# Regrouping the steady-state block loop: all first products before all second products on the tensor engine, with matching new orders on the scalar and vector engines

A Trainium2 kernel in raw Bass, reviewed for correctness before it was run.

## The reference

~~~python
import numpy as np
import jax
import jax.numpy as jnp
def _softmax(x, axis=-1):
    return jax.nn.softmax(x, axis=axis)
def _gelu(x):
    return jax.nn.gelu(x, approximate=True)
def _silu(x):
    return jax.nn.silu(x)
def _sigmoid(x):
    return jax.nn.sigmoid(x)
def _layernorm(x, axis=-1, eps=1e-05):
    m = jnp.mean(x, axis=axis, keepdims=True)
    v = jnp.var(x, axis=axis, keepdims=True)
    return (x - m) / jnp.sqrt(v + eps)
def _scatter_add(tgt, idx, src, axis=0):
    return tgt.at[idx].add(src)
def _segment_sum(src, seg, n):
    return jax.ops.segment_sum(src, seg, n)
kernel_name = 'mk_cond_seq_d1_seqx_r4_e78fef'
def setup_inputs(seed: int=0):
    np.random.seed(seed)
    _w = jnp.asarray
    def _rec_inputs():
        import jax
        import jax.numpy as jnp
        _rk = jax.random.key(seed)
        x = -0.0002928 + 1 * jax.random.normal(jax.random.fold_in(_rk, 1), (32, 64, 256), jnp.float32)
        _lenS = 64 - jax.random.randint(jax.random.fold_in(_rk, 7), (32,), 0, max(1, 64 // 4) + 1, jnp.int32)
        _lenS2 = 64 - jax.random.randint(jax.random.fold_in(_rk, 8), (32,), 0, max(1, 64 // 4) + 1, jnp.int32)
        itok_B_0_7 = jax.random.randint(jax.random.fold_in(_rk, 11), (32,), 0, 8, jnp.int32)
        return (x, itok_B_0_7)
    x, itok_B_0_7 = _rec_inputs()
    def _L0_cond_setup():
        import jax, jax.numpy as jnp
        import numpy as np
        E, H, I = (8, 256, 1024)
        B, S = (4, 256)
        LN_EPS = 1e-12
        key = jax.random.key(seed)
        ks = jax.random.split(key, 8)
        x = jax.random.normal(ks[0], (B, S, H), dtype=jnp.float32)
        expert_idx = jax.random.randint(ks[1], (B,), 0, E, dtype=jnp.int64)
        Wi = jax.random.normal(ks[2], (E, H, I), dtype=jnp.float32) * 0.02
        bi = jnp.zeros((E, I), dtype=jnp.float32)
        Wo = jax.random.normal(ks[3], (E, I, H), dtype=jnp.float32) * 0.02
        bo = jnp.zeros((E, H), dtype=jnp.float32)
        gamma = jnp.ones((E, H), dtype=jnp.float32)
        beta = jnp.zeros((E, H), dtype=jnp.float32)
        return {'input_tensor': x, 'expert_idx': expert_idx, 'Wi': Wi, 'bi': bi, 'Wo': Wo, 'bo': bo, 'gamma': gamma, 'beta': beta}
    _L0_cond_all = _L0_cond_setup()
    _L0_cond_in = {k: v for k, v in _L0_cond_all.items() if k in ('Wi', 'bi', 'Wo', 'bo', 'gamma', 'beta')}
    del _L0_cond_all
    return {'x': x, 'itok_B_0_7': itok_B_0_7, 'L0_cond_Wi': _L0_cond_in['Wi'], 'L0_cond_bi': _L0_cond_in['bi'], 'L0_cond_Wo': _L0_cond_in['Wo'], 'L0_cond_bo': _L0_cond_in['bo'], 'L0_cond_gamma': _L0_cond_in['gamma'], 'L0_cond_beta': _L0_cond_in['beta']}
def reference(x, itok_B_0_7, L0_cond_Wi, L0_cond_bi, L0_cond_Wo, L0_cond_bo, L0_cond_gamma, L0_cond_beta):
    import jax
    import jax.numpy as jnp
    def _L0_cond_ref(input_tensor, expert_idx, Wi, bi, Wo, bo, gamma, beta):
        import jax, jax.numpy as jnp
        import numpy as np
        E, H, I = (8, 256, 1024)
        B, S = (4, 256)
        LN_EPS = 1e-12
        Wi_b = Wi[expert_idx]
        bi_b = bi[expert_idx]
        Wo_b = Wo[expert_idx]
        bo_b = bo[expert_idx]
        g_b = gamma[expert_idx]
        be_b = beta[expert_idx]
        h = jax.nn.gelu(jnp.einsum('bsh,bhi->bsi', input_tensor, Wi_b) + bi_b[:, None, :], approximate=False)
        o = jnp.einsum('bsi,bih->bsh', h, Wo_b) + bo_b[:, None, :]
        r = o + input_tensor
        mu = jnp.mean(r, axis=-1, keepdims=True)
        var = jnp.mean(jnp.square(r - mu), axis=-1, keepdims=True)
        y = (r - mu) * jax.lax.rsqrt(var + LN_EPS)
        return y * g_b[:, None, :] + be_b[:, None, :]
    x = _L0_cond_ref(x, itok_B_0_7, L0_cond_Wi, L0_cond_bi, L0_cond_Wo, L0_cond_bo, L0_cond_gamma, L0_cond_beta)
    return x
_drawn_inputs = setup_inputs
def setup_inputs(seed=0):
    import zlib
    import numpy as np
    out = dict(_drawn_inputs(seed))
    spreads = {'L0_cond_bi': (0.0, 0.1),
     'L0_cond_bo': (0.0, 0.1),
     'L0_cond_gamma': (1.0, 0.2),
     'L0_cond_beta': (0.0, 0.1)}
    factors = {}
    for name, (base, spread) in spreads.items():
        noise = np.random.default_rng([zlib.crc32(name.encode()), seed]).standard_normal(out[name].shape)
        drawn = base * np.exp(spread * noise) if base else spread * noise
        out[name] = jnp.asarray(drawn.astype(out[name].dtype))
    for name, factor in factors.items():
        out[name] = (out[name] * factor).astype(out[name].dtype)
    return out
~~~

## The kernel before

This version passed the check below.

~~~python
from contextlib import ExitStack
import concourse.bass as bass
from concourse import mybir
FP32 = mybir.dt.float32
FP32R = mybir.dt.float32r
I32 = mybir.dt.int32
ALU = mybir.AluOpType
ACT = mybir.ActivationFunctionType
P = 128
LN_EPS = 1e-12
RAW_BANKS = ()
def expert_ffn(nc, xr, xt, idx, wi, wo, par, out):
    B = idx.shape[0]
    S, H = xr.shape[1:]
    E = wi.shape[0]
    IC = wo.shape[2] // H
    HC = H // P
    QUAD = 4
    N = QUAD * S
    MIN_BLOCKS = E
    MAX_BLOCKS = E + (B - 1) // QUAD
    SLOTS = QUAD * MAX_BLOCKS
    FIRST = QUAD * E
    LATER = SLOTS - FIRST
    ROWS = B + SLOTS
    BANKS = IC // 2
    SPLIT = [q for q in range(BANKS) if q not in RAW_BANKS]
    NS = len(SPLIT)
    SPLIT_CHUNKS = 2 * NS
    assert SPLIT == list(range(NS)) and NS >= 2
    WO_PIECES = [(0, IC // 2), (IC // 2, SPLIT_CHUNKS)]
    WARM_UP = (5, 4, 2)
    PIECE = 2048
    WI_RING, WO_RING, PAR_RING, XT_RING, X_RING = 3, 3, 4, 3, 6
    T_EXPERT, T_BLOCKS = SLOTS, SLOTS + MAX_BLOCKS - E
    T_ALL = T_BLOCKS + 1
    FAR = 1024.0
    ctx = ExitStack()
    with ctx:
        def sb(name, shape, dt=FP32):
            return ctx.enter_context(nc.sbuf_tensor(name, shape, dt))
        def pb(name, shape, dt=FP32):
            return ctx.enter_context(nc.psum_tensor(name, shape, dt))
        def sem(name):
            return ctx.enter_context(nc.semaphore(name))
        wi_in = sb("wi_in", [P, WI_RING, IC, HC, P])
        wi_hi = sb("wi_hi", [P, 2, IC, HC, P], FP32R)
        wi_lo = sb("wi_lo", [P, 2, IC, HC, P], FP32R)
        wo_in = sb("wo_in", [P, WO_RING, IC, H])
        wo_r = sb("wo_r", [P, 2, SPLIT_CHUNKS, 2, H], FP32R)
        params = sb("params", [P, PAR_RING, 3 * H + IC])
        xT_in = sb("xT_in", [P, XT_RING, QUAD, HC, S])
        xT_r = sb("xT_r", [P, 2, HC, 2, N], FP32R)
        xs = sb("xs", [P, X_RING, 2, H])
        h_hi = sb("h_hi", [P, 2, SPLIT_CHUNKS, N], FP32R)
        h_lo = sb("h_lo", [P, 2, SPLIT_CHUNKS, N], FP32R)
        h_first = sb("h_first", [P, IC, N])
        h_raw = sb("h_raw", [P, 2, max(1, IC - SPLIT_CHUNKS), N])
        r = sb("r", [P, 2, H])
        centred = sb("centred", [P, 2, H])
        stats = sb("stats", [P, 2, 6])
        meanvar = sb("meanvar", [P, 2, 2])
        total = sb("total", [P, 2])
        less_mean = sb("less_mean", [P, 2])
        squares = sb("squares", [P, H])
        deviation = sb("deviation", [P, 2])
        var_eps = sb("var_eps", [P, 2])
        minus_half = sb("minus_half", [P, 1])
        first_bias = sb("first_bias", [P, 2, IC])
        rstd = sb("rstd", [P, 2])
        warm = sb("warm", [P, P])
        gelu_of_any = sb("gelu_of_any", [P, 1])
        idx_i = sb("idx_i", [B, B + 1], I32)
        key = sb("key", [B, B + 1])
        same = sb("same", [B, B])
        after = sb("after", [B, B])
        before = sb("before", [B, B])
        ones = sb("ones", [B, P])
        rank = sb("rank", [B, 1])
        mine = sb("mine", [B, E, QUAD])
        placed = sb("placed", [B, SLOTS])
        fours = sb("fours", [B, MAX_BLOCKS - E])
        is_lead = sb("is_lead", [B, MAX_BLOCKS - E])
        lead = sb("lead", [B, 1])
        not_later = sb("not_later", [B, 1])
        shift = sb("shift", [B, 1])
        slot_of = sb("slot_of", [B, 1])
        leads_block = sb("leads_block", [B, MAX_BLOCKS - E])
        expert_iota = sb("expert_iota", [B, E, QUAD])
        place_iota = sb("place_iota", [B, E, QUAD])
        slot_iota = sb("slot_iota", [B, LATER])
        sample_less = sb("sample_less", [B, SLOTS])
        table_base = sb("table_base", [1, T_ALL])
        table = sb("table", [1, T_ALL], I32)
        row_base = sb("row_base", [P, SLOTS // 2])
        row_of = sb("row_of", [P, SLOTS // 2], I32)
        preact = pb("preact", [P, BANKS, 512])
        sums_ps = pb("sums_ps", [P, 2, 2, 512])
        tab_ps, later_ps = sums_ps[:, 1, 0, :], sums_ps[:, 1, 1, :]
        idx_loaded = sem("idx_loaded")
        wi_loaded = [sem(f"wi_loaded{i}") for i in range(WI_RING)]
        first_wi_loaded = [[sem(f"first_wi_loaded{t}_{i}") for i in range(2)] for t in range(2)]
        first_wo_loaded = [sem(f"first_wo_loaded{i}") for i in range(2)]
        first_bias_loaded = sem("first_bias_loaded")
        wo_loaded = [sem(f"wo_loaded{i}") for i in range(WO_RING)]
        par_loaded = [sem(f"par_loaded{i}") for i in range(PAR_RING)]
        xT_loaded = [sem(f"xT_loaded{i}") for i in range(XT_RING)]
        x_loaded = [sem(f"x_loaded{i}") for i in range(X_RING)]
        stored = [sem(f"stored{i}") for i in range(X_RING)]
        const_step = sem("const_step")
        fills_done = sem("fills_done")
        sort_step = sem("sort_step")
        ranked = sem("ranked")
        permuted = sem("permuted")
        samples_ready = sem("samples_ready")
        table_ready = sem("table_ready")
        spread = sem("spread")
        rows_ready = sem("rows_ready")
        wi_hi_done = sem("wi_hi_done")
        wi_lo_done = sem("wi_lo_done")
        wo_hi_done = sem("wo_hi_done")
        wo_lo_done = [sem(f"wo_lo_done{i}") for i in range(2)]
        x_hi_done = sem("x_hi_done")
        x_ready = sem("x_ready")
        preact_ready = sem("preact_ready")
        gelu_done = sem("gelu_done")
        h_hi_done = sem("h_hi_done")
        h_lo_done = sem("h_lo_done")
        sums_part = sem("sums_part")
        xs_ready = sem("xs_ready")
        sums_taken = sem("sums_taken")
        stats_done = sem("stats_done")
        mean_done = sem("mean_done")
        deviation_done = sem("deviation_done")
        var_ready = sem("var_ready")
        rstd_ready = sem("rstd_ready")
        centred_done = sem("centred_done")
        y_ready = sem("y_ready")
        block = ctx.enter_context(nc.Block())
        def wi_piece(piece):
            return piece * IC // 2, (piece + 1) * IC // 2
        def wi_count(t, piece):
            return 2 * (t - 1) + piece + 1
        def flat(tile, i, chunks):
            return tile[:, i, chunks[0]:chunks[1], :, :].rearrange("p c k n -> p (c k n)")
        def loads_of(t, ring):
            return 16 * (t // ring + 1)
        def entry(eng, at, hi, lo=0):
            return eng.value_load(table[0:1, at:at + 1], min_val=lo, max_val=hi)
        def samples(eng, t):
            at = QUAD * t
            return nc.values_load_multi_w_load_instructions(
                table[0:1, at:at + QUAD], engines=[eng.engine], min_val=0, max_val=ROWS - 1,
                skip_runtime_bounds_check_because="the sort places rows 0 to ROWS - 1")[1]
        def expert(eng, t):
            if t < E:
                return t
            at = T_EXPERT + t - E
            return nc.values_load(table[0:1, at:at + 1], engines=[eng.engine], min_val=0, max_val=E - 1,
                                  skip_runtime_bounds_check_because="the sort places experts 0 to E - 1")
        def row(which, t):
            return params[:, t % PAR_RING, which * H:(which + 1) * H]
        def x_got(t):
            return xT_in[:, t % XT_RING, :, :, :].rearrange("p j k s -> p k j s")
        def x_part(t, part):
            return xT_r[:, t % 2, :, part, :].rearrange("p k (j s) -> p k j s", j=QUAD)
        def slot(t, j):
            return xs[(j % 2) * S:(j % 2 + 1) * S, t % X_RING, j // 2, :]
        def load_wi(eng, t, e):
            if t == WI_RING:
                eng.wait_ge(preact_ready, BANKS)
            elif t > WI_RING:
                eng.wait_ge(wi_lo_done, wi_count(t - WI_RING, 1))
            eng.dma_start(flat(wi_in, t % WI_RING, (0, IC)),
                          wi[bass.ds(e, 1), :, :].rearrange("o p f -> (o p) f"), max_dma_last_dim=PIECE).then_inc(wi_loaded[t % WI_RING], 16)
        def load_wo(eng, t, e):
            if t > WO_RING:
                for piece in range(2):
                    eng.wait_ge(wo_lo_done[piece], t - WO_RING)
            if t == WO_RING or t > WO_RING and RAW_BANKS:
                eng.wait_ge(sums_part, 4 * (t - WO_RING) + 4)
            eng.dma_start(wo_in[:, t % WO_RING, :, :].rearrange("p c h -> p (c h)"),
                          wo[bass.ds(e, 1), :, :].rearrange("o p f -> (o p) f"), max_dma_last_dim=PIECE).then_inc(wo_loaded[t % WO_RING], 16)
        def load_params(eng, t, e):
            if t >= PAR_RING:
                eng.wait_ge(y_ready, 2 * (t - PAR_RING) + 2)
            eng.dma_start(params[:, t % PAR_RING, :],
                          par[bass.ds(e, 1), :, :].rearrange("o p f -> (o p) f"), max_dma_last_dim=PIECE).then_inc(par_loaded[t % PAR_RING], 16)
        def load_xT(eng, t, slots=range(QUAD)):
            if t == XT_RING:
                eng.wait_ge(preact_ready, BANKS)
            elif t > XT_RING:
                eng.wait_ge(x_ready, t - XT_RING)
            rows = samples(eng, t)
            for j in slots:
                eng.dma_start(xT_in[:, t % XT_RING, j, :, :].rearrange("p k s -> p (k s)"),
                              xt[bass.ds(rows[j], 1), :, :].rearrange("o p f -> (o p) f")).then_inc(
                                  xT_loaded[t % XT_RING], 16)
        def rows_of(t, tile):
            return bass.IndirectOffsetOnAxis(ap=row_of[:, 2 * t + tile:2 * t + tile + 1], axis=0)
        def load_x(pool, t):
            if t >= X_RING:
                pool.wait_ge(stored[t % X_RING], 4 * loads_of(t - X_RING, X_RING))
            for tile in range(2):
                pool.indirect_dma_start(xs[:, t % X_RING, tile, :], None, xr.rearrange("o s h -> (o s) h"),
                                        rows_of(t, tile)).then_inc(x_loaded[t % X_RING], 16)
        def store(eng, t, slots):
            rows = samples(eng, t)
            for j in slots:
                eng.wait_ge(y_ready, 2 * t + j // 2 + 1)
                eng.dma_start(out[bass.ds(rows[j], 1), :, :].rearrange("o s h -> (o s) h"), slot(t, j)).then_inc(
                    stored[t % X_RING], 16)
        def from_block(eng, n, t, iteration, end, jump_first=False):
            if t == MAX_BLOCKS:
                end(t)
            elif t == MIN_BLOCKS or jump_first:
                with eng.If(n > t):
                    iteration(t, t + 1)
                    from_block(eng, n, t + 1, iteration, end, jump_first)
                    eng.nop()
                with eng.Else():
                    end(t)
                    eng.nop()
            else:
                with eng.If(n < t + 1):
                    end(t)
                    eng.nop()
                with eng.Else():
                    iteration(t, t + 1)
                    from_block(eng, n, t + 1, iteration, end, jump_first)
                    eng.nop()
        def with_next(eng, n, t, iteration, end):
            if t + 1 == MAX_BLOCKS:
                iteration(t, False)
                end(t + 1)
            elif t + 1 == MIN_BLOCKS:
                with eng.If(n > t + 1):
                    iteration(t, True)
                    with_next(eng, n, t + 1, iteration, end)
                    eng.nop()
                with eng.Else():
                    iteration(t, False)
                    end(t + 1)
                    eng.nop()
            else:
                with eng.If(n < t + 2):
                    iteration(t, False)
                    end(t + 1)
                    eng.nop()
                with eng.Else():
                    iteration(t, True)
                    with_next(eng, n, t + 1, iteration, end)
                    eng.nop()
        @block.sync
        def _(sp):
            sp.wait_ge(idx_loaded, 16)
            sp.dma_start(first_bias[:, :, :], par[0:2, :, 3 * H:3 * H + IC].rearrange("e p c -> p e c")).then_inc(first_bias_loaded, 16)
            sp.wait_ge(samples_ready, 1)
            load_xT(sp, 0, (0, 1))
            load_xT(sp, 1)
            sp.wait_ge(first_wo_loaded[0], 16)
            load_wi(sp, 2, 2)
            load_xT(sp, 2)
            load_wo(sp, 1, 1)
            load_params(sp, 0, 0)
            load_params(sp, 1, 1)
            load_params(sp, 2, 2)
            load_wo(sp, 2, 2)
            def iteration(t, ahead):
                if ahead:
                    e = expert(sp, t + 2)
                    load_wi(sp, t + 2, e)
                    load_xT(sp, t + 2)
                    load_params(sp, t + 2, e)
                if t >= 2:
                    store(sp, t - 2, (2, 3))
                if t >= 1:
                    store(sp, t - 1, (0, 1))
                if ahead:
                    load_wo(sp, t + 2, e)
            def end(t):
                iteration(t - 2, False)
                iteration(t - 1, False)
                store(sp, t - 2, (2, 3))
                store(sp, t - 1, (0, 1, 2))
                for i in range(X_RING):
                    sp.wait_ge(stored[i], 4 * 16 * len(range(i, t, X_RING)))
            sp.wait_ge(table_ready, 1)
            n = entry(sp, T_BLOCKS, MAX_BLOCKS, MIN_BLOCKS)
            for t in range(1, MIN_BLOCKS - 2):
                iteration(t, True)
            from_block(sp, n, MIN_BLOCKS, lambda t, _: iteration(t - 2, True), end, jump_first=True)
        @block.gpsimd
        def _(pool):
            def iota(tile, pattern, base, channel_multiplier=0):
                nc.gpsimd.iota(tile, pattern, base=base, channel_multiplier=channel_multiplier,
                               allow_small_or_imprecise_dtypes=True).then_inc(const_step, 1)
            pool.wait_ge(fills_done, 1)
            nc.gpsimd.affine_select(out=before[:, :], in_=ones[:, 0:B], compare_op=ALU.is_gt, fill=0.0, base=0,
                                    pattern=[[-1, B]], channel_multiplier=1).then_inc(const_step, 1)
            iota(expert_iota[:, :, :], [[1, E], [0, QUAD]], 0)
            iota(sample_less[:, :], [[-1, SLOTS]], -B, 1)
            iota(place_iota[:, :, :], [[0, E], [1, QUAD]], 0)
            iota(table_base[:, 0:SLOTS], [[1, SLOTS]], B)
            iota(fours[:, :], [[QUAD, MAX_BLOCKS - E]], QUAD)
            iota(slot_iota[:, :], [[1, LATER]], FIRST)
            pool.wait_ge(const_step, 7)
            for half in range(2):
                iota(row_base[half * S:(half + 1) * S, :], [[2 * S, SLOTS // 2]], (B + half) * S, 1)
            def residual(t):
                pool.wait_ge(x_loaded[t % X_RING], 2 * loads_of(t, X_RING))
                pool.wait_ge(par_loaded[t % PAR_RING], loads_of(t, PAR_RING))
                for tile in range(2):
                    nc.gpsimd.tensor_tensor(xs[:, t % X_RING, tile, :], xs[:, t % X_RING, tile, :], row(0, t),
                                            ALU.add).then_inc(xs_ready, 1)
            def root(t, tile, last=False):
                at = 2 * t + tile + 1
                if not last:
                    pool.wait_ge(deviation_done, at)
                    nc.gpsimd.tensor_scalar(var_eps[:, tile:tile + 1], deviation[:, tile:tile + 1], 1.0 / H, LN_EPS,
                                            ALU.mult, ALU.add).then_inc(var_ready, 1)
                pool.wait_ge(var_ready, at)
                nc.gpsimd.tensor_tensor(rstd[:, tile:tile + 1], var_eps[:, tile:tile + 1], minus_half[:, :],
                                        ALU.pow).then_inc(rstd_ready, 1)
            def iteration(t, ahead, has=True):
                if t >= 3:
                    root(t - 2, 1)
                if has:
                    residual(t)
                if t >= 1:
                    root(t - 1, 0)
                if t == 1:
                    root(0, 1)
                if ahead:
                    load_x(pool, t + 2)
            def end(t):
                iteration(t - 2, False)
                iteration(t - 1, False)
                iteration(t, False, has=False)
                root(t - 1, 1, last=True)
            pool.wait_ge(fills_done, 3)
            pool.wait_ge(table_ready, 1)
            n = entry(pool, T_BLOCKS, MAX_BLOCKS, MIN_BLOCKS)
            pool.wait_ge(rows_ready, 2)
            load_x(pool, 0)
            pool.wait_ge(wi_loaded[2], 16)
            load_x(pool, 1)
            for t in range(MIN_BLOCKS - 2):
                iteration(t, True)
            from_block(pool, n, MIN_BLOCKS, lambda t, _: iteration(t - 2, True), end)
        @block.scalar
        def _(act):
            def load_first_wi(t):
                half = IC // 2 * HC * P
                for i in range(2):
                    a, z = wi_piece(i)
                    act.dma_start(flat(wi_in, t, (a, z)), wi[t, :, i * half:(i + 1) * half],
                                  max_dma_last_dim=PIECE).then_inc(first_wi_loaded[t][i], 16)
            act.dma_start(idx_i[:, :], idx).then_inc(idx_loaded, 16)
            load_first_wi(0)
            act.wait_ge(fills_done, 3)
            nc.scalar.activation(gelu_of_any[:, :], minus_half[:, :], ACT.Gelu)
            act.wait_ge(samples_ready, 1)
            load_xT(act, 0, (2, 3))
            for i, (a, z) in enumerate([(0, IC // 2), (IC // 2, IC)]):
                act.dma_start(wo_in[:, 0, a:z, :].rearrange("p c h -> p (c h)"), wo[0, :, a * H:z * H],
                              max_dma_last_dim=PIECE).then_inc(first_wo_loaded[i], 16)
            load_first_wi(1)
            act.wait_ge(table_ready, 1)
            n = entry(act, T_BLOCKS, MAX_BLOCKS, MIN_BLOCKS)
            def wi_high(t, piece):
                if t == 1:
                    act.wait_ge(first_wi_loaded[t][piece], 16)
                else:
                    act.wait_ge(wi_loaded[t % WI_RING], loads_of(t, WI_RING) - (16 if t % WI_RING < 2 else 0))
                if t >= 3:
                    act.wait_ge(preact_ready, BANKS * (t - 2) + BANKS)
                nc.scalar.activation(flat(wi_hi, t % 2, wi_piece(piece)), flat(wi_in, t % WI_RING, wi_piece(piece)),
                                     ACT.Copy).then_inc(wi_hi_done, 1)
            def x_high(t):
                act.wait_ge(xT_loaded[t % XT_RING], 4 * loads_of(t, XT_RING))
                if t >= 3:
                    act.wait_ge(preact_ready, BANKS * (t - 2) + BANKS)
                nc.scalar.activation(x_part(t, 0), x_got(t), ACT.Copy).then_inc(x_hi_done, 1)
            def wo_high(t, piece):
                a, b = WO_PIECES[piece]
                act.wait_ge(wo_loaded[t % WO_RING], loads_of(t, WO_RING) - (16 if t % WO_RING == 0 else 0))
                if t >= 2:
                    act.wait_ge(sums_part, 4 * (t - 2) + 4)
                nc.scalar.activation(wo_r[:, t % 2, a:b, 0, :], wo_in[:, t % WO_RING, a:b, :],
                                     ACT.Copy).then_inc(wo_hi_done, 1)
            def gelu(t, q):
                act.wait_ge(preact_ready, BANKS * t + q + 1)
                if q == 0 and t < 2:
                    act.wait_ge(first_bias_loaded, 16)
                elif q == 0:
                    act.wait_ge(par_loaded[t % PAR_RING], loads_of(t, PAR_RING))
                if q == NS and t >= 2:
                    act.wait_ge(sums_part, 4 * (t - 2) + 4)
                bias = first_bias[:, t, :] if t < 2 else params[:, t % PAR_RING, 3 * H:3 * H + IC]
                for c in (2 * q, 2 * q + 1):
                    pre = preact[:, q, (c % 2) * N:(c % 2 + 1) * N]
                    to = h_first[:, c, :] if t == 0 else pre if q < NS else h_raw[:, t % 2, c - SPLIT_CHUNKS, :]
                    done = nc.scalar.activation(to, pre, ACT.Gelu, bias=bias[:, c:c + 1])
                done.then_inc(gelu_done, 1)
            def h_high(t, q):
                if q >= NS:
                    return
                act.wait_ge(gelu_done, BANKS * t + q + 1)
                if t >= 2:
                    act.wait_ge(sums_part, 4 * (t - 2) + 4)
                nc.scalar.activation(h_hi[:, t % 2, 2 * q:2 * q + 2, :].rearrange("p c n -> p (c n)"), preact[:, q, :],
                                     ACT.Copy).then_inc(h_hi_done, 1)
            def deviations(t, tile):
                at = 2 * t + tile + 1
                act.wait_ge(mean_done, at)
                act.wait_ge(deviation_done, at - 1)
                nc.scalar.activation(squares[:, :], r[:, tile, :], ACT.Square, bias=less_mean[:, tile:tile + 1],
                                     accum_out=deviation[:, tile:tile + 1]).then_inc(deviation_done, 1)
            def iteration(t, has_next):
                if t == 1:
                    wi_high(2, 0)
                    x_high(2)
                    wi_high(2, 1)
                    wo_high(1, 0)
                    wo_high(1, 1)
                    gelu(1, 0)
                    h_high(1, 0)
                    gelu(1, 1)
                    h_high(1, 1)
                    gelu(1, 2)
                    h_high(1, 2)
                    deviations(0, 0)
                    deviations(0, 1)
                    gelu(1, 3)
                    h_high(1, 3)
                    return
                if has_next:
                    wi_high(t + 1, 0)
                if t >= 3:
                    deviations(t - 2, 1)
                gelu(t, 0)
                h_high(t, 0)
                if has_next:
                    x_high(t + 1)
                wo_high(t, 0)
                gelu(t, 1)
                h_high(t, 1)
                if has_next:
                    wi_high(t + 1, 1)
                if t >= 1:
                    deviations(t - 1, 0)
                gelu(t, 2)
                h_high(t, 2)
                wo_high(t, 1)
                gelu(t, 3)
                h_high(t, 3)
            def end(t):
                deviations(t - 2, 1)
                deviations(t - 1, 0)
                store(act, t - 1, (3,))
            for q in range(BANKS):
                gelu(0, q)
            wi_high(1, 0)
            x_high(1)
            wi_high(1, 1)
            for t in range(1, MIN_BLOCKS - 1):
                iteration(t, True)
            with_next(act, n, MIN_BLOCKS - 1, iteration, end)
        @block.vector
        def _(dve):
            steps = [0]
            def chain(ins):
                steps[0] += 1
                ins.then_inc(sort_step, 1)
                dve.wait_ge(sort_step, steps[0])
            nc.vector.memset(ones[:, :], 1.0).then_inc(fills_done, 1)
            nc.vector.memset(warm[:, :], 1.0).then_inc(fills_done, 1)
            nc.vector.memset(minus_half[:, :], -0.5).then_inc(fills_done, 1)
            nc.vector.memset(table_base[:, T_EXPERT:T_BLOCKS], 0.0).then_inc(fills_done, 1)
            nc.vector.memset(table_base[:, T_BLOCKS:T_ALL], float(E)).then_inc(fills_done, 1)
            dve.wait_ge(idx_loaded, 16)
            chain(nc.vector.tensor_copy(key[:, :], idx_i[:, :]))
            own = key[:, B:B + 1]
            dve.wait_ge(const_step, 4)
            nc.vector.scalar_tensor_tensor(same[:, :], key[:, 0:B], own, before[:, :], ALU.is_equal, ALU.mult,
                                           accum_out=rank[:, :])
            chain(nc.vector.scalar_tensor_tensor(mine[:, :, :], expert_iota[:, :, :], own,
                                                 sample_less[:, 0:FIRST].rearrange("b (e r) -> b e r", r=QUAD),
                                                 ALU.is_equal, ALU.mult))
            chain(nc.vector.scalar_tensor_tensor(placed[:, 0:FIRST].rearrange("b (e r) -> b e r", r=QUAD),
                                                 place_iota[:, :, :], rank[:, 0:1], mine[:, :, :], ALU.is_equal, ALU.mult))
            dve.wait_ge(const_step, 7)
            nc.vector.tensor_scalar(is_lead[:, :], fours[:, :], rank[:, 0:1], None, ALU.is_equal, ALU.add,
                                    accum_out=lead[:, :])
            chain(nc.vector.tensor_scalar(after[:, :], key[:, 0:B], own, None, ALU.is_gt))
            dve.wait_ge(permuted, 1)
            nc.vector.tensor_tensor(table[:, 0:FIRST], tab_ps[0:1, 0:FIRST], table_base[:, 0:FIRST], ALU.add).then_inc(
                samples_ready, 1)
            chain(nc.vector.tensor_scalar(not_later[:, :], rank[:, :], float(QUAD), -FAR, ALU.is_lt, ALU.mult))
            chain(nc.vector.scalar_tensor_tensor(shift[:, :], rank[:, :], float(FIRST - QUAD), not_later[:, :], ALU.add,
                                                 ALU.add))
            dve.wait_ge(ranked, 1)
            chain(nc.vector.scalar_tensor_tensor(slot_of[:, :], later_ps[0:B, 0:1], float(QUAD), shift[:, :], ALU.mult,
                                                 ALU.add))
            nc.vector.scalar_tensor_tensor(placed[:, FIRST:SLOTS], slot_iota[:, :], slot_of[:, 0:1],
                                           sample_less[:, FIRST:SLOTS], ALU.is_equal, ALU.mult)
            chain(nc.vector.tensor_scalar(leads_block[:, :], slot_iota[:, :].rearrange("b (t s) -> b s t", s=QUAD)[:, 0, :],
                                          slot_of[:, 0:1], None, ALU.is_equal))
            dve.wait_ge(permuted, 2)
            nc.vector.tensor_tensor(table[:, FIRST:T_ALL], later_ps[0:1, FIRST:T_ALL], table_base[:, FIRST:T_ALL],
                                    ALU.add).then_inc(table_ready, 1)
            dve.wait_ge(const_step, 9)
            dve.wait_ge(spread, 1)
            for half in range(2):
                rows = slice(half * S, (half + 1) * S)
                nc.vector.scalar_tensor_tensor(row_of[rows, :], tab_ps[rows, 256:256 + SLOTS].rearrange(
                    "p (t h) -> p h t", h=2)[:, half, :], float(S), row_base[rows, :], ALU.mult, ALU.add).then_inc(rows_ready, 1)
            dve.wait_ge(table_ready, 1)
            n = entry(dve, T_BLOCKS, MAX_BLOCKS, MIN_BLOCKS)
            def wi_low(t, piece):
                dve.wait_ge(wi_hi_done, wi_count(t, piece))
                nc.vector.tensor_tensor(flat(wi_lo, t % 2, wi_piece(piece)), flat(wi_in, t % WI_RING, wi_piece(piece)),
                                        flat(wi_hi, t % 2, wi_piece(piece)).bitcast(FP32), ALU.subtract).then_inc(wi_lo_done, 1)
            def wo_low(t, piece):
                a, b = WO_PIECES[piece]
                dve.wait_ge(wo_hi_done, 2 * (t - 1) + piece + 1)
                nc.vector.tensor_tensor(wo_r[:, t % 2, a:b, 1, :], wo_in[:, t % WO_RING, a:b, :],
                                        wo_r[:, t % 2, a:b, 0, :].bitcast(FP32), ALU.subtract).then_inc(wo_lo_done[piece], 1)
            def x_low(t):
                dve.wait_ge(x_hi_done, t)
                nc.vector.tensor_tensor(x_part(t, 1), x_got(t), x_part(t, 0).bitcast(FP32), ALU.subtract).then_inc(x_ready, 1)
            def h_low(t, q):
                if q >= NS:
                    return
                dve.wait_ge(h_hi_done, NS * (t - 1) + q + 1)
                hi, lo = (x[:, t % 2, 2 * q:2 * q + 2, :].rearrange("p c n -> p (c n)") for x in (h_hi, h_lo))
                nc.vector.tensor_tensor(lo, preact[:, q, :], hi.bitcast(FP32), ALU.subtract).then_inc(h_lo_done, 1)
            def centre(t, tile):
                at = 2 * t + tile + 1
                dve.wait_ge(xs_ready, at)
                dve.wait_ge(sums_part, 4 * t + 2 * tile + 2)
                nc.vector.scalar_tensor_tensor(r[:, tile, :], sums_ps[:, t % 2, tile, 0:H], 1.0, xs[:, t % X_RING, tile, :],
                                               ALU.mult, ALU.add, accum_out=total[:, tile:tile + 1]).then_inc(sums_taken, 1)
                dve.wait_ge(sums_taken, at)
                nc.vector.tensor_scalar(less_mean[:, tile:tile + 1], total[:, tile:tile + 1], -1.0 / H, None,
                                        ALU.mult).then_inc(mean_done, 1)
                dve.wait_ge(mean_done, at)
                nc.vector.scalar_tensor_tensor(centred[:, tile, :], r[:, tile, :], less_mean[:, tile:tile + 1], row(1, t),
                                               ALU.add, ALU.mult).then_inc(centred_done, 1)
            def centre_last(t, tile):
                at = 2 * t + tile + 1
                dve.wait_ge(xs_ready, at)
                dve.wait_ge(sums_part, 4 * t + 2 * tile + 2)
                nc.vector.tensor_tensor(r[:, tile, :], sums_ps[:, t % 2, tile, 0:H], xs[:, t % X_RING, tile, :],
                                        ALU.add).then_inc(sums_taken, 1)
                dve.wait_ge(sums_taken, at)
                nc.vector.bn_stats(stats[:, tile, :], r[:, tile, :]).then_inc(stats_done, 1)
                dve.wait_ge(stats_done, 1)
                nc.vector.bn_aggr(meanvar[:, tile, :], stats[:, tile, :]).then_inc(mean_done, 1)
                dve.wait_ge(mean_done, at)
                nc.vector.tensor_scalar(var_eps[:, tile:tile + 1], meanvar[:, tile, 1:2], LN_EPS, None,
                                        ALU.add).then_inc(var_ready, 1)
                nc.vector.scalar_tensor_tensor(centred[:, tile, :], r[:, tile, :], meanvar[:, tile, 0:1], row(1, t),
                                               ALU.subtract, ALU.mult).then_inc(centred_done, 1)
            def finish(t, tile):
                at = 2 * t + tile + 1
                dve.wait_ge(centred_done, at)
                dve.wait_ge(rstd_ready, at)
                nc.vector.scalar_tensor_tensor(xs[:, t % X_RING, tile, :], centred[:, tile, :], rstd[:, tile:tile + 1],
                                               row(2, t), ALU.mult, ALU.add).then_inc(y_ready, 1)
            def iteration(t, has_next, has=True):
                if t == 1:
                    wi_low(2, 0)
                    x_low(2)
                    wi_low(2, 1)
                    wo_low(1, 0)
                    wo_low(1, 1)
                    h_low(1, 0)
                    h_low(1, 1)
                    centre(0, 0)
                    centre(0, 1)
                    h_low(1, 2)
                    return
                if t == 2:
                    h_low(1, 3)
                    wi_low(3, 0)
                    finish(0, 0)
                elif not has:
                    centre(t - 2, 1)
                else:
                    centre(t - 2, 1)
                    h_low(t - 1, 3)
                    wo_low(t - 1, 1)
                    if has_next:
                        wi_low(t + 1, 0)
                if has:
                    h_low(t, 0)
                finish(t - 2, 1)
                if has_next:
                    x_low(t + 1)
                centre(t - 1, 0)
                if has:
                    h_low(t, 1)
                if has_next:
                    wi_low(t + 1, 1)
                if has:
                    wo_low(t, 0)
                    h_low(t, 2)
                if has and not has_next:
                    wo_low(t, 1)
                    h_low(t, 3)
                finish(t - 1, 0)
            def end(t):
                iteration(t, False, has=False)
                centre_last(t - 1, 1)
                finish(t - 1, 1)
            wi_low(1, 0)
            x_low(1)
            wi_low(1, 1)
            for t in range(1, MIN_BLOCKS - 1):
                iteration(t, True)
            with_next(dve, n, MIN_BLOCKS - 1, iteration, end)
        @block.tensor
        def _(pe):
            def warm_up(count):
                for _ in range(count):
                    nc.tensor.matmul(preact[:, 0, 0:P], warm[:, :], warm[:, :], start=True, stop=True)
            pe.wait_ge(fills_done, 2)
            warm_up(WARM_UP[0])
            one = ones[:, 0:1]
            pe.wait_ge(sort_step, 3)
            nc.tensor.matmul(tab_ps[0:1, 0:FIRST], one, placed[:, 0:FIRST], start=True, stop=True).then_inc(permuted, 1)
            pe.wait_ge(sort_step, 4)
            nc.tensor.matmul(later_ps[0:B, 0:1], after[:, :], lead[:, :], start=True, stop=True).then_inc(ranked, 1)
            warm_up(WARM_UP[1])
            pe.wait_ge(sort_step, 8)
            nc.tensor.matmul(later_ps[0:1, FIRST:SLOTS], one, placed[:, FIRST:SLOTS], start=True, stop=True)
            nc.tensor.matmul(later_ps[0:1, T_EXPERT:T_BLOCKS], key[:, B:B + 1], leads_block[:, :], start=True, stop=True)
            nc.tensor.matmul(later_ps[0:1, T_BLOCKS:T_ALL], lead[:, :], one, start=True, stop=True).then_inc(permuted, 1)
            pe.wait_ge(samples_ready, 1)
            nc.tensor.matmul(tab_ps[:, 256:256 + SLOTS], ones[:, :], placed[:, :], start=True, stop=True).then_inc(spread, 1)
            warm_up(WARM_UP[2])
            def add_both_parts(columns, weight, parts, stop):
                nc.tensor.matmul(columns, weight, parts[:, 0, :], start=False, stop=False)
                return nc.tensor.matmul(columns, weight, parts[:, 1, :], start=False, stop=stop)
            def first_product(t, q):
                if q == 0:
                    if t == 0:
                        pe.wait_ge(xT_loaded[0], 16 * QUAD)
                    else:
                        pe.wait_ge(x_ready, t)
                if t >= 1:
                    if q < NS and t >= 2:
                        pe.wait_ge(h_lo_done, NS * (t - 2) + q + 1)
                    else:
                        pe.wait_ge(gelu_done, BANKS * (t - 1) + q + 1)
                piece, first_bank_of_piece = q // (BANKS // 2), q % (BANKS // 2) == 0
                if first_bank_of_piece and t == 0:
                    pe.wait_ge(first_wi_loaded[0][piece], 16)
                elif first_bank_of_piece:
                    pe.wait_ge(wi_lo_done, wi_count(t, piece))
                for c in (2 * q, 2 * q + 1):
                    columns = preact[:, q, (c % 2) * N:(c % 2 + 1) * N]
                    for k in range(HC):
                        if t == 0:
                            last = nc.tensor.matmul(columns.rearrange("p (j s) -> p j s", j=QUAD), wi_in[:, 0, c, k, :],
                                                    xT_in[:, 0, :, k, :], start=(k == 0), stop=(k == HC - 1))
                            continue
                        nc.tensor.matmul(columns, wi_lo[:, t % 2, c, k, :], xT_r[:, t % 2, k, 0, :], start=(k == 0),
                                         stop=False)
                        last = add_both_parts(columns, wi_hi[:, t % 2, c, k, :], xT_r[:, t % 2, k, :, :], k == HC - 1)
                last.then_inc(preact_ready, 1)
            def second_product(t, part):
                tile, half = part // 2, part % 2
                if half == 0 and t == 1:
                    pe.wait_ge(rows_ready, 2)
                elif half == 0 and t >= 2:
                    pe.wait_ge(sums_taken, 2 * (t - 2) + tile + 1)
                tokens = slice(tile * P, (tile + 1) * P)
                columns = sums_ps[:, t % 2, tile, 0:H]
                for c in range(half * IC // 2, (half + 1) * IC // 2):
                    if c % 2 == 0 and tile == 0:
                        if c < SPLIT_CHUNKS and t >= 1:
                            pe.wait_ge(h_lo_done, NS * (t - 1) + c // 2 + 1)
                        else:
                            pe.wait_ge(gelu_done, BANKS * t + c // 2 + 1)
                    for piece, (first, _) in enumerate(WO_PIECES):
                        if c == first and tile == 0 and t == 0:
                            pe.wait_ge(first_wo_loaded[piece], 16)
                        elif c == first and tile == 0:
                            pe.wait_ge(wo_lo_done[piece], t)
                    if t == 0:
                        last = nc.tensor.matmul(columns, h_first[:, c, tokens], wo_in[:, 0, c, :], start=(c == 0),
                                                stop=(c == IC - 1))
                        continue
                    if c >= SPLIT_CHUNKS:
                        last = nc.tensor.matmul(columns, h_raw[:, t % 2, c - SPLIT_CHUNKS, tokens],
                                                wo_in[:, t % WO_RING, c, :], start=False, stop=(c == IC - 1))
                        continue
                    nc.tensor.matmul(columns, h_lo[:, t % 2, c, tokens], wo_r[:, t % 2, c, 0, :], start=(c == 0), stop=False)
                    last = add_both_parts(columns, h_hi[:, t % 2, c, tokens], wo_r[:, t % 2, c, :, :], c == IC - 1)
                last.then_inc(sums_part, 1)
            def iteration(t, _):
                for q in range(4):
                    first_product(t, q)
                    second_product(t - 1, q)
            def end(t):
                for part in range(4):
                    second_product(t - 1, part)
            for q in range(BANKS):
                first_product(0, q)
            for part in range(4):
                second_product(0, part)
            for q in range(BANKS):
                first_product(1, q)
            pe.wait_ge(table_ready, 1)
            n = entry(pe, T_BLOCKS, MAX_BLOCKS, MIN_BLOCKS)
            for t in range(2, MIN_BLOCKS):
                iteration(t, True)
            from_block(pe, n, MIN_BLOCKS, iteration, end)
def kernel(x, itok_B_0_7, L0_cond_Wi, L0_cond_bi, L0_cond_Wo, L0_cond_bo, L0_cond_gamma, L0_cond_beta):
    import numpy as np
    import concourse.bacc as bacc
    from concourse.bass_utils import run_bass_kernel_spmd
    x, Wi, bi, Wo, bo, gamma, beta = (np.asarray(a) for a in (
        x, L0_cond_Wi, L0_cond_bi, L0_cond_Wo, L0_cond_bo, L0_cond_gamma, L0_cond_beta))
    B, S, H = x.shape
    E, _, I = Wi.shape
    HC, IC = H // P, I // P
    slots = 4 * (E + (B - 1) // 4)
    experts = np.asarray(itok_B_0_7)
    rows = np.concatenate([x, np.zeros((slots, S, H), x.dtype)])
    bias = np.broadcast_to(np.concatenate([bo, gamma, beta], 1)[:, None, :], (E, P, 3 * H))
    arrays = {
        "x_rows": rows,
        "x_columns": rows.reshape(B + slots, S, HC, P).transpose(0, 3, 2, 1).reshape(B + slots, P, HC * S),
        "experts": np.concatenate([np.broadcast_to(experts, (B, B)), experts[:, None]], 1),
        "w_in": Wi.reshape(E, HC, P, IC, P).transpose(0, 2, 3, 1, 4).reshape(E, P, IC * HC * P),
        "w_out": Wo.reshape(E, IC, P, H).transpose(0, 2, 1, 3).reshape(E, P, IC * H),
        "vectors": np.concatenate([bias, bi.reshape(E, IC, P).transpose(0, 2, 1)], 2),
    }
    arrays = {name: np.ascontiguousarray(a) for name, a in arrays.items()}
    nc = bacc.Bacc("TRN2", target_bir_lowering=False, num_devices=1)
    args = [nc.dram_tensor(name, a.shape, mybir.dt.from_np(a.dtype), kind="ExternalInput").ap()
            for name, a in arrays.items()]
    y = nc.dram_tensor("y_rows", rows.shape, FP32, kind="ExternalOutput").ap()
    expert_ffn(nc, *args, y)
    result = run_bass_kernel_spmd(nc, [arrays], core_ids=[0])
    return result.results[0]["y_rows"][:B]
~~~

## The change

The per-block loop is simplified by phase. The tensor engine issues all four `first_product(t, q)` banks and then the four `second_product(t - 1, part)` quarters, rather than alternating them. The scalar engine runs the four gelu and high-part steps back to back and then splits the next block's operands. The vector engine takes its low parts in the same order, and `finish` of a block's first tile moves into the following iteration beside that of its second tile.

~~~diff
--- before.py
+++ after.py
@@ -438,24 +438,17 @@
                 if has_next:
                     wi_high(t + 1, 0)
                 if t >= 3:
                     deviations(t - 2, 1)
-                gelu(t, 0)
-                h_high(t, 0)
+                for q in range(BANKS):
+                    gelu(t, q)
+                    h_high(t, q)
                 if has_next:
                     x_high(t + 1)
+                    wi_high(t + 1, 1)
                 wo_high(t, 0)
-                gelu(t, 1)
-                h_high(t, 1)
-                if has_next:
-                    wi_high(t + 1, 1)
-                if t >= 1:
-                    deviations(t - 1, 0)
-                gelu(t, 2)
-                h_high(t, 2)
                 wo_high(t, 1)
-                gelu(t, 3)
-                h_high(t, 3)
+                deviations(t - 1, 0)
             def end(t):
                 deviations(t - 2, 1)
                 deviations(t - 1, 0)
                 store(act, t - 1, (3,))
@@ -583,37 +576,33 @@
                     h_low(1, 2)
                     return
                 if t == 2:
                     h_low(1, 3)
-                    wi_low(3, 0)
-                    finish(0, 0)
-                elif not has:
-                    centre(t - 2, 1)
                 else:
                     centre(t - 2, 1)
-                    h_low(t - 1, 3)
-                    wo_low(t - 1, 1)
-                    if has_next:
-                        wi_low(t + 1, 0)
+                if has_next:
+                    wi_low(t + 1, 0)
+                finish(t - 2, 0)
                 if has:
                     h_low(t, 0)
+                    if t >= 3:
+                        wo_low(t - 1, 1)
+                    h_low(t, 1)
                 finish(t - 2, 1)
+                if has:
+                    h_low(t, 2)
+                    h_low(t, 3)
                 if has_next:
                     x_low(t + 1)
-                centre(t - 1, 0)
-                if has:
-                    h_low(t, 1)
-                if has_next:
                     wi_low(t + 1, 1)
                 if has:
                     wo_low(t, 0)
-                    h_low(t, 2)
-                if has and not has_next:
-                    wo_low(t, 1)
-                    h_low(t, 3)
-                finish(t - 1, 0)
+                    if not has_next:
+                        wo_low(t, 1)
+                centre(t - 1, 0)
             def end(t):
                 iteration(t, False, has=False)
+                finish(t - 1, 0)
                 centre_last(t - 1, 1)
                 finish(t - 1, 1)
             wi_low(1, 0)
             x_low(1)
@@ -701,11 +690,12 @@
                     nc.tensor.matmul(columns, h_lo[:, t % 2, c, tokens], wo_r[:, t % 2, c, 0, :], start=(c == 0), stop=False)
                     last = add_both_parts(columns, h_hi[:, t % 2, c, tokens], wo_r[:, t % 2, c, :, :], c == IC - 1)
                 last.then_inc(sums_part, 1)
             def iteration(t, _):
-                for q in range(4):
+                for q in range(BANKS):
                     first_product(t, q)
-                    second_product(t - 1, q)
+                for part in range(4):
+                    second_product(t - 1, part)
             def end(t):
                 for part in range(4):
                     second_product(t - 1, part)
             for q in range(BANKS):
~~~

## The check

The check is the build for the chip, then a run in the instruction-level simulator with its race detector on. The run must end, and the outputs must be finite and agree with the reference within bounds. The ways it can end:

A. it passes
B. a data race: two accesses to the same memory (SBUF, PSUM or DRAM) that nothing orders, a PSUM bank conflict among them
C. a semaphore race: a wait that different increments can meet, or an increment or clear that is not ordered with a wait and can change what the wait sees
D. deadlock or hang: instructions wait on each other for ever, whether the build finds the cycle, the simulator stops, or the run times out
E. NaN or inf turns up in an output or on the way
F. wrong values: finite, but they differ from the reference by more than the check allows
G. a read of memory that was never written or still holds another tile's data, or an access out of bounds
H. the build refuses the kernel: no space, an operand or instruction that the hardware rules do not allow, or a check of the builder such as low-precision accumulation
I. the chip stops the program with an error

## The review, before the run

Sizes: `IC` 8, `BANKS` = `NS` = 4, blocks 8 to 15. The change adds no buffers and alters no wait thresholds. The risks are therefore increments that are lost, doubled or reordered, cycles of waits, and protection that came only from the old order.

**Increment order and counts.**
- `h_low`: trip 1 does (1,0..2). Trip 2 does (1,3) and then (2,0..3). Later trips do (t,0..3). No pair is missed or doubled, so `NS * (t - 1) + q + 1` holds.
- `wo_low`: (1,0) and (1,1) come in trip 1 and (2,0) in trip 2. From trip 3, `wo_low(t - 1, 1)` is followed by `wo_low(t, 0)`. The last trip adds `wo_low(t, 1)` under `if not has_next`. Each piece's semaphore therefore counts t.
- `wi_high`, `wo_high`, `x_high` and the matching lows keep ascending order.
- `centre` still runs (t-2,1), (t-1,0). `finish` now runs (t-2,0), (t-2,1) in one trip, so `y_ready` keeps its sequence. `end` supplies `finish(t - 1, 0)`, which left the loop body.
- `deviations` still runs (t-2,1), then (t-1,0).

**Cycles of waits.**
- `second_product(t-1, 0)` needs `wo_lo_done[1] >= t-1`. That increment comes in vector trip t, behind `h_low(t, 0)`, which needs `first_product(t, 0)`. The tensor engine issues that product earlier in its trip, so there is no cycle.
- `first_product(t, *)` needs `h_low(t-1, *)`, `x_low(t)` and both `wi_low(t)`. All are in vector trip t-1, except h_low(1,3), which opens trip 2. From vector trip 2 on, trip t-1's waits on the tensor engine reach no further than `second_product(t-2, 1)`, from tensor trip t-1; those of vector trip 1 reach no further than `first_product(1, 2)`, which stands before the tensor engine's first trip.
- `centre(t-1, 0)` closes vector trip t and needs `second_product(t-1, 1)` from tensor trip t. Scalar `deviations(t-1, 0)` closes scalar trip t, after every scalar result that vector trip t uses.
- Sync trip t stops at `store(sp, t - 1, (0, 1))` until `finish(t-1, 0)`, now in vector trip t+1 behind `wi_low(t+2, 0)`. `load_wi(sp, t + 2, e)` is issued before that store, so its data arrives. Of trip t's loads only `load_wo(t+2)` is held back, and its first use is scalar trip t+2.
- `load_params(t+2)` waits for `finish(t-2, 1)` in vector trip t, which uses older parameters only.
- Pool `load_x(t+2)` needs the stores of block t-4, which Sync completes in trip t-2.

**Single-copy buffers.** This place deserves the least trust, because `r`, `centred`, `less_mean`, `deviation` and `rstd` have one copy per tile and `finish(·, 0)` moved. In trip t, `finish(t-2, 0)` precedes `centre(t-1, 0)` on the vector engine, and that `centre` waits on its own later `sums_taken` and `mean_done` increments before it writes `centred`, so `centred` survives. That `finish` waits on `rstd_ready`, which follows the pool's read of `deviation`, which follows the scalar read of `r` and `less_mean`. The next `centre` therefore overwrites nothing still in use. `rstd` is rewritten only after the new `centre` reaches the pool through `mean_done` and `deviation_done`. Tile 1 has the same order: centre, finish, next trip's centre.

**A semaphore with two writers.** Pool `root` and `centre_last` both increment `var_ready`. In `end`, `finish(t - 1, 0)` stands before `centre_last(t - 1, 1)` and waits for `rstd_ready >= 2(t-1)+1`. The pool's own increment and wait have passed by then. With those two lines swapped, the pool's wait could be met by the wrong increment; as written it cannot.

**PSUM.** `first_product(t, q)` overwrites bank q only after `h_lo_done` for h_low(t-1,q). Scalar `gelu`, `h_high` and vector `h_low` on one bank are chained by `gelu_done` and `h_hi_done`. `sums_ps` is rewritten two blocks later behind `sums_taken`. Tiles 0 and 1 lie in different banks.

**Double buffers.** `wi_hi`, `wi_lo` and `xT_r` are guarded by `preact_ready >= 4(t-2)+4`. `h_hi`, `h_lo` and `wo_r` are guarded by `sums_part >= 4(t-2)+4`. These lines are unchanged and sit on the writing path. The parameter, input and store rings also keep their guards.

**Last blocks.** For n = 8, vector `end(8)` runs centre(6,1), finish(6,0), finish(6,1), centre(7,0), finish(7,0), then the last tile. The scalar and pool ends supply the matching deviations and roots in that order. Longer runs repeat the same pattern.

**Numerics, shapes, build.** The arithmetic, start/stop flags and operand shapes are identical, and no new instruction form appears.

Chances: A 93%, B 2%, C 1%, D 2%, E 0.3%, F 1%, G 0.3%, H 0.3%, I 0.1%.
Forecast: A

## The result

The version passed the check. It also gave the right result on a Trainium2 chip.

## An earlier try

An earlier version of this change deadlocked:

~~~text
DeadlockException: Deadlock detected!
simulate(): machine quiescent with 48 timeline(s) still parked — deadlock:
  core 0 I-2477: parked on SemWait { wait: SyncWait { sync_type: semaphore, id: 158, ant_name: Some("deviation_done"), wait_mode: sem_ge_imm, wait_value: Some(15), wait_reg: None }, receive_overhead_ns: 35 }
  core 0 I-2479: parked on DeviceAcquire { device: Engine { engine: Pool, component: WAIT_STAGE }, role: OTHER, parts: DeviceParts { mask: 65535, mode: 0 } }
  core 0 I-2481: parked on DeviceAcquire { device: Engine { engine: Pool, component: WAIT_STAGE }, role: OTHER, parts: DeviceParts { mask: 65535, mode: 0 } }
  core 0 I-2483: parked on DeviceAcquire { device: Engine { engine: Pool, component: WAIT_STAGE }, role: OTHER, parts: DeviceParts { mask: 65535, mode: 0 } }
  core 0 I-2485: parked on DeviceAcquire { device: Engine { engine: Pool, component: WAIT_STAGE }, role: OTHER, parts: DeviceParts { mask: 65535, mode: 0 } }
  core 0 I-2487: parked on DeviceAcquire { device: Engine { engine: Pool, component: WAIT_STAGE }, role: OTHER, parts: DeviceParts { mask: 65535, mode: 0 } }
[cut]
~~~

From that version to this one:

~~~diff
--- before.py
+++ after.py
@@ -446,8 +446,8 @@
                     x_high(t + 1)
                     wi_high(t + 1, 1)
                 wo_high(t, 0)
+                wo_high(t, 1)
                 deviations(t - 1, 0)
-                wo_high(t, 1)
             def end(t):
                 deviations(t - 2, 1)
                 deviations(t - 1, 0)
~~~

## Which parts matter

Each of these was run through the same check:

- the change without its part at lines 442 to 457 (from `gelu(t, 0)`) of the kernel before: deadlocked ("DeadlockException: Deadlock detected! / simulate(): machine quiescent with 12 timeline(s) still parked — deadlock: /   core 0 I-2368: parked on SemWait { wait: SyncWait { sync_type: semaphore, id: 158, ant_name: Some("deviation_done"), wait_mode: sem_ge_imm, wait_value: Some(3), wait_reg: None }, receive_overhead_ns: 35 }")
- the change without its part at lines 587 to 605 (from `wi_low(3, 0)`) of the kernel before: failed with a data race ("RaceCondition: Single-core race (core 0) / WRITE(r) without proper synchronization with prior op READ(r) which is Activation instruction #58, but this WRITE is only synchronized with Activation instructions through #56. / Prior Instruction I-3019 : ACT Activation wait:S[deviation_done]>=2 out=[dt.float32@squares_set:[[256, 128], [1, 256]], dt.float32@deviation_set:[[2, 128], [1, 1]]] in=[dt.float32@r_set:[[512, 128], [1, 256]], dt.float32@less_mean_set:[[2, 128], [1, 1]], 1, 0] func=ActivationFunctionType.Square  update:S[deviation_done]++1")
- the change without its part at lines 609 to 616 (from `h_low(t, 2)`) of the kernel before: failed with a data race ("RaceCondition: Single-core race (core 0) / WRITE(h_lo) without proper synchronization with prior op WRITE(h_lo) which is DVE instruction #44, but this WRITE is only synchronized with DVE instructions through #38. / Prior Instruction I-4131 : DVE TensorTensor wait:S[h_hi_done]>=7 out=[dt.float32r@h_lo_set+1024:[[4096, 128], [1, 512]]] in=[dt.float32@preact_set+1024:[[2048, 128], [1, 512]], dt.float32@h_hi_set+1024:[[4096, 128], [1, 512]]] op=AluOpType.subtract  update:S[h_lo_done]++1")

## Why

**Scalar order against vector order.** This is the riskiest place, and the earlier try decides it. That version's scalar trip issued `wo_high(t, 0)`, then `deviations(t - 1, 0)`, then `wo_high(t, 1)`. The vector engine's last trip issues `wo_low(t, 0)`, then `wo_low(t, 1)` under `if not has_next:`, then `centre(t - 1, 0)`.

- Scalar stops at `deviations(t - 1, 0)`, which waits on `mean_done` from `centre(t - 1, 0)`. On the vector engine that stands behind `wo_low(t, 1)`.
- Vector stops at `wo_low(t, 1)`, which waits on `wo_hi_done` from `wo_high(t, 1)`. On the scalar engine that stands behind `deviations(t - 1, 0)`.

In the other trips from trip 2 on, `wo_low(t, 1)` moves to the next vector trip, after `centre(t - 1, 0)`, so only the last trip closes the cycle. The numbers agree. The parked Pool wait, `deviation_done` at 15, is 2·7+0+1, so `root(7, 0)` waits for `deviations(7, 0)` of scalar trip 8. There `wo_low(8, 1)` needs `wo_hi_done` 16 and `deviations(7, 0)` needs `mean_done` 15. Trip 8 must then be the last, which gives nine blocks. The scalar and vector waiters are not in the printed log. They follow from the code and from the repair, which only swapped these two lines.

The shipped scalar trip ends with `deviations(t - 1, 0)`, and the vector trip ends with `centre(t - 1, 0)`. Everything that vector trip needs from scalar is therefore issued before scalar waits on that `centre`. Scalar's earlier wait in the trip, in `deviations(t - 2, 1)`, is for the `centre(t - 2, 1)` that opens the vector trip.

**Two engines changed together.** The run without the scalar part shows the dependence. The old scalar trip has `deviations(t - 1, 0)` before `gelu(t, 2)` and `h_high(t, 2)`. The new vector trip has `h_low(t, 2)` before `centre(t - 1, 0)`. In trip 2 scalar waits for `centre(1, 0)`, behind `h_low(2, 2)`, and vector waits for `h_high(2, 2)`, behind `deviations(1, 0)`. The parked value 3 is 2·1+0+1, the count that `deviations(1, 0)` would give.

**Single-copy `r`.** `finish(t - 2, 0)` now stands earlier in the trip than `centre(t - 1, 0)`. Its wait on `rstd_ready` follows the Pool's `root`, which waits on `deviation_done`, and so follows the scalar read of `r`. The run that restored lines 587 to 605 raced on `r`. The named reader waits for `deviation_done` 2, so it is `deviations(1, 0)`. That mixture holds `centre(t - 1, 0)` twice in one trip with no tile-0 `finish` between. The race fits the claim that `finish` is the guard, but the doubled call is its plain cause.

**Low parts.** The run that restored lines 609 to 616 raced on `h_lo`. Its wait of 7 is 4·(2−1)+2+1, so `h_low(2, 2)` was issued twice. This shows that each `h_low` must be issued once. The mixture also lost `centre(t - 1, 0)`, but the race was reported first.

**PSUM.** From block 2 on, `first_product(t, q)` overwrites bank q only after `pe.wait_ge(h_lo_done, NS * (t - 2) + q + 1)`, and `sums_ps` waits on `sums_taken` from two blocks back. Neither depends on alternating the two products.

**Not settled.** The old tensor order with the new scalar and vector orders was not run. In `end`, `centre_last(t - 1, 1)` before `finish(t - 1, 0)` was not run either. It would put the vector increment of `var_ready` ahead of that `finish`'s wait on the Pool. By the count above the earlier try had nine blocks, and no run printed shows the branches for other block counts.

## On a chip

The page on ScalarE activation tables says an activation is evaluated from fitted tables with an error bound, 4 ulp for gelu, and nothing shown says whether the simulator uses the same tables, so a simulator pass alone leaves the chip's exact values open. The chip run gave the right result; whether that covers other block counts rests on nothing shown.

## The review in hindsight

The forecast was right. The deciding step was "Scalar `deviations(t-1, 0)` closes scalar trip t, after every scalar result that vector trip t uses." That is the property the earlier try lacked, by one line. The review stated it in a single sentence and did not set the last trip's `wo_low(t, 1)` beside it, though that was the tightest case.

This statement is inaccurate: "`second_product(t-1, 0)` needs `wo_lo_done[1] >= t-1`". Part 0 covers chunks 0 to 3 and waits on `wo_lo_done[0]`; chunk 4, where `WO_PIECES` starts its second piece, belongs to part 1. The conclusion is unaffected, since part 1 comes later on the tensor engine.

It gave least trust to the single-copy buffers. The runs point first to the wait cycle between scalar and vector, although the race in the run with the doubled `centre` was on `r`, one of those buffers.

## What to carry to other kernels

When in-order engines are reordered, write each pair's trip side by side. Check that whatever one engine must supply for a step of the other stands before its own wait on that step. Do this separately for the last trip: here, from trip 2 on, one operand split is pulled forward only when there is no next block, and only that trip closed the cycle. Change the engines' orders together, since a new order on one engine against the old order on another deadlocked, and count each moved call once per block.
